# A change to a kernel

A Trainium2 kernel in Tile. Each change is traced through the code before it is run; then its result is given, and at the end why.

## The inputs

From the reference program:

~~~python
kernel_name = 'mk_seq_preln_d1_jaxref_r4_86b858'
def setup_inputs(seed: int=0):
    np.random.seed(seed)
    _w = jnp.asarray
    def _L0_attn_setup():
        import math
        import jax, jax.numpy as jnp
        import numpy as np
        N_EMBD = 256
        N_HEAD = 16
        HEAD_DIM = N_EMBD // N_HEAD
        def alibi_slopes(n_heads):
            start = 2.0 ** (-2.0 ** (-(math.log2(n_heads) - 3)))
            return np.array([start * start ** i for i in range(n_heads)], dtype=np.float32)
        key = jax.random.key(seed)
        k1, k2, k3 = jax.random.split(key, 3)
        B, T, C = (2, 512, N_EMBD)
        x = jax.random.normal(k1, (B, T, C), dtype=jnp.float32)
        w_attn = jax.random.normal(k2, (3 * C, C), dtype=jnp.float32) * (1.0 / math.sqrt(C))
        w_proj = jax.random.normal(k3, (C, C), dtype=jnp.float32) * (1.0 / math.sqrt(C))
        return {'x': x, 'w_attn': w_attn, 'w_proj': w_proj}
    _L0_attn_in = _L0_attn_setup()
    def _L0_ffn_setup():
        import jax, jax.numpy as jnp
        import numpy as np
        H = 16
        E = 8
        EPS = 1e-05
        def _layernorm(x, g, b):
            mu = jnp.mean(x, axis=-1, keepdims=True)
            var = jnp.mean(jnp.square(x - mu), axis=-1, keepdims=True)
            return (x - mu) * jax.lax.rsqrt(var + EPS) * g + b
        key = jax.random.key(seed)
        T, B, C = (256, 8, 256)
        ks = jax.random.split(key, 12)
        s = 0.02
        return {'x': jax.random.normal(ks[0], (T, B, C), jnp.float32), 'in_proj_w': jax.random.normal(ks[1], (3 * C, C), jnp.float32) * s, 'in_proj_b': jnp.zeros((3 * C,), jnp.float32), 'out_w': jax.random.normal(ks[2], (C, C), jnp.float32) * s, 'out_b': jnp.zeros((C,), jnp.float32), 'ln1_g': jnp.ones((C,), jnp.float32), 'ln1_b': jnp.zeros((C,), jnp.float32), 'router_w': jax.random.normal(ks[3], (E, C), jnp.float32) * s, 'router_b': jnp.zeros((E,), jnp.float32), 'w1': jax.random.normal(ks[4], (E, C, C), jnp.float32) * s, 'b1': jnp.zeros((E, C), jnp.float32), 'w2': jax.random.normal(ks[5], (E, C, C), jnp.float32) * s, 'b2': jnp.zeros((E, C), jnp.float32), 'ln2_g': jnp.ones((C,), jnp.float32), 'ln2_b': jnp.zeros((C,), jnp.float32)}
    _L0_ffn_in = _L0_ffn_setup()
    _d = {'L0_attn_x': _L0_attn_in['x'], 'L0_attn_w_attn': _L0_attn_in['w_attn'], 'L0_attn_w_proj': _L0_attn_in['w_proj'], 'L0_ffn_in_proj_w': _L0_ffn_in['in_proj_w'], 'L0_ffn_in_proj_b': _L0_ffn_in['in_proj_b'], 'L0_ffn_out_w': _L0_ffn_in['out_w'], 'L0_ffn_out_b': _L0_ffn_in['out_b'], 'L0_ffn_ln1_g': _L0_ffn_in['ln1_g'], 'L0_ffn_ln1_b': _L0_ffn_in['ln1_b'], 'L0_ffn_router_w': _L0_ffn_in['router_w'], 'L0_ffn_router_b': _L0_ffn_in['router_b'], 'L0_ffn_w1': _L0_ffn_in['w1'], 'L0_ffn_b1': _L0_ffn_in['b1'], 'L0_ffn_w2': _L0_ffn_in['w2'], 'L0_ffn_b2': _L0_ffn_in['b2'], 'L0_ffn_ln2_g': _L0_ffn_in['ln2_g'], 'L0_ffn_ln2_b': _L0_ffn_in['ln2_b']}
    _x0 = _d['L0_attn_x']
    _d['L0_attn_x'] = jax.random.normal(jax.random.fold_in(jax.random.key(seed), 1), (4, 1024, 256), dtype=_x0.dtype)
    del _x0
    return _d
~~~

## The kernel

This version passes the check below. Parts that the changes do not touch are left out, as marked.

~~~python
import math
from contextlib import ExitStack
import concourse.bass as bass
import concourse.tile as tile
from concourse import mybir
from concourse._compat import with_exitstack
F32 = mybir.dt.float32
BF16 = mybir.dt.bfloat16
I32 = mybir.dt.int32
AF = mybir.ActivationFunctionType
ALU = mybir.AluOpType
AX = mybir.AxisListType
PSUM = bass.MemoryType.PSUM
P = 128
B, T, C = 4, 1024, 256
H, D, E = 16, 16, 8
S = 32
G = H // 4
NT = T // P
CC = C // P
QC = 512
EPS = 1e-5
W = 256
PC = W // P
NC = T // W
VD = D + 1
VS = (H - 1) * VD + S + 1
PARTS = ((0, 1, 2, 3, 4, 5), (6, 7))
NOWHERE = 1 << 20
STEEP = -400.0
MASKED = -1e30
LEAST, MOST = 1e-15, 1e15
X_BUFS = 10
N_PROBS = 7
TURNED = 2
EARLY = 5
KQ_BUFS = 2
D_SLOT, E_SLOT = 5.6, 2.5
EXP_ZERO = -126 * math.log(2.0)
IDENT, MASK_Q, MASK_K, K_ROWS, SLOPES, Q_ROW, IOTA, EARLIER = (
    0, P, 2 * P, 3 * P, 3 * P + T, 3 * P + T + G, 3 * P + T + G + 1, 3 * P + T + G + 1 + E,
)
N_CONST = EARLIER + E * E
B_IN, B_OUT, G1, B1, G2, B2, RB = 0, 3 * C, 4 * C, 5 * C, 6 * C, 7 * C, 8 * C
N_ROWS = 8 * C + E
@with_exitstack
def general_layer(ctx: ExitStack, tc: tile.TileContext, x, wq, wk, wv, wp, w_in, w_out, w_r,
               w1, b1, w2, b2, rows, consts, pick, out):
    nc = tc.nc
    pool = lambda name, bufs, **k: tc.tile_pool(name=name, bufs=bufs, **k)
    keep = ctx.enter_context(pool("keep", 1))
    small = ctx.enter_context(pool("small", 4))
    con = keep.tile([P, N_CONST], F32, tag="con", name="con")
    xs = [keep.tile([P, NT, C], F32, tag=f"x{b}", name=f"x{b}") for b in range(B)]
# ... lines 55 to 61 left out
    def load(name, src, shape, engine=nc.sync, into=keep):
        t = into.tile(shape, F32, tag=name, name=name)
        engine.dma_start(t, src)
        return t
# ... lines 66 to 79 left out
    bf = keep.tile([P, 3 * P], BF16, tag="bf", name="bf")
# ... lines 81 to 83 left out
    pick_bf = keep.tile([E, E * P], BF16, tag="pick_bf", name="pick_bf")
    nc.vector.tensor_copy(pick_bf, pick_sb)
    eps = keep.tile([P, 1], F32, tag="eps", name="eps")
    nc.gpsimd.memset(eps, EPS)
    def row(at, n=C):
        return row_sb[:, at:at + n]
    def normalised(dst, src, n, name):
        stats = small.tile([P, NT, 6], F32, tag="stats", name=f"stats_{name}")
        mv = small.tile([P, NT, 2], F32, tag="mv", name=f"mv_{name}")
        rstd = small.tile([P, NT], F32, tag="rstd", name=f"rstd_{name}")
# ... lines 94 to 102 left out
    def flipped(dst, src, psum, tag, name, copy):
        for cc in range(CC):
            pt = psum.tile([P, QC], F32, tag=tag, name=f"{name}_{cc}")
            for i in range(4):
                nc.tensor.transpose(
                    pt[:, i * P:(i + 1) * P], src[:, i, cc * P:(cc + 1) * P], ident
                )
            copy(dst[:, cc], pt)
    with first as part:
# ... lines 112 to 114 left out
        ps_s = part.enter_context(pool("ps_s", 3, space=PSUM))
        ps_v = part.enter_context(pool("ps_v", 1, space=PSUM))
        ps_m = part.enter_context(pool("ps_m", 1, space=PSUM))
        values, lowest = [], []
        for n in range(2):
            v = pad.tile([P, NT, H, S], F32, tag=f"v{n}", name=f"v{n}")
# ... lines 121 to 123 left out
            m = pad.tile([P, NT, P], F32, tag=f"low{n}", name=f"low{n}")
# ... lines 125 to 127 left out
        def prepare(b):
            xt = act.tile([P, CC, T], F32, tag="xt", name=f"xt_{b}")
            turned[b] = xt
            for hf in range(2):
                xn = act.tile([P, half, C], F32, tag="xn", name=f"xn_{b}_{hf}")
# ... lines 133 to 141 left out
            for i in range(NT):
                pm = ps_m.tile([P, QC], F32, tag="m", name=f"vp_{b}_{i}")
# ... lines 144 to 154 left out
        def largest(b, g):
            name = f"{b}_{g}"
            xt = turned[b]
            qt = heads.tile([P, T], F32, tag="q", name=f"q_{name}")
            kt = heads.tile([P, T], F32, tag="k", name=f"k_{name}")
            for hf in range(T // QC):
                at = slice(hf * QC, (hf + 1) * QC)
                for w, t in ((wq_sb, qt), (wk_sb, kt)):
                    pm = ps_m.tile([P, QC], F32, tag="m", name=f"qkp_{name}")
# ... lines 164 to 179 left out
            part_low = small.tile([P, 2, NT, 4], F32, tag="part_low", name=f"low_{name}")
            nc.gpsimd.memset(part_low[:, 1, :half], 3e38)
            for i in range(NT):
                for c in range(i // half + 1):
                    own = c == i // half
                    width = (i % half + 1) * P if own else QC
                    for pair in range(2):
                        ps = ps_s.tile([P, 2, QC], F32, tag="s", name=f"sq_{name}")
# ... lines 188 to 208 left out
            for hf in range(2):
                pm = ps_m.tile([P, QC], F32, tag="m", name=f"mp_{name}")
# ... lines 211 to 218 left out
        def attend(b, g, ys):
# ... lines 220 to 222 left out
            for c in range(T // QC):
                n_k = half * (c + 1)
                pv = ps_v.tile([P, QC], F32, tag="v", name=f"pv_{name}")
                def weigh(kb, off, pair, pt):
                    for j in range(2):
                        h = 2 * pair + j
                        nc.tensor.matmul(
                            pv[h * S:(h + 1) * S, off:], vt[:, kb, 4 * g + h], pt[:, j, off:],
                            start=kb == 0, stop=kb == n_k - 1,
                        )
                waiting = []
                for kb in range(n_k):
                    own = kb >= half * c
                    off = (kb - half * c) * P if own else 0
                    for pair in range(2):
                        ps = ps_s.tile([P, 2, QC], F32, tag="s", name=f"sk_{name}")
# ... lines 239 to 248 left out
                        pt = probs.tile([P, 2, QC], F32, tag="p", name=f"p_{name}")
# ... lines 250 to 256 left out
                yt = act.tile([P, QC], F32, tag="yt", name=f"yt_{name}")
                nc.scalar.copy(yt, pv)
                pm = ps_m.tile([P, 4, 4, S], F32, tag="m", name=f"yp_{name}")
# ... lines 260 to 263 left out
                share = small.tile([P, 4, 4], F32, tag="share", name=f"share_{name}")
# ... lines 265 to 274 left out
        def project(b, ys):
            for c in range(T // QC):
                yc = act.tile([P, CC, QC], F32, tag="yc", name=f"yc_{b}_{c}", bufs=1)
                flipped(yc, ys[c], ps_m, "m", f"ycp_{b}_{c}", nc.vector.tensor_copy)
                for i in range(half):
                    pm = ps_m.tile([P, QC], F32, tag="m", name=f"op_{b}_{c}")
# ... lines 281 to 287 left out
        def ahead(b, g):
            if b < B:
                if g == 0:
                    yield from prepare(b)
                yield from largest(b, g)
        def steps(gen, n):
            for _ in range(n):
                if next(gen, gen) is gen:
                    return
        steps(ahead(0, 0), 1000)
        for b in range(B):
            ys = [
                act.tile([P, half, C], F32, tag="ys", name=f"ys_{b}_{c}", bufs=3)
# ... lines 301 to 308 left out
    with ExitStack() as part:
# ... lines 310 to 315 left out
        w1_sb = wts.tile([P, E, CC, C], F32, tag="w1", name="w1")
        w2_sb = wts.tile([P, E, CC, C], F32, tag="w2", name="w2")
# ... lines 318 to 321 left out
        def wide(a):
            return a.unsqueeze(1).to_broadcast([P, B] + list(a.shape)[1:])
        state = [dict() for _ in range(NT)]
        def front(i):
            st = state[i]
            u = act.tile([P, B, C], F32, tag="u", name=f"u_{i}", bufs=1)
            normalised(lambda t: u[:, t], lambda t: xs[t][:, i], B, f"u_{i}")
            ut = act.tile([P, CC, QC], F32, tag="ut", name=f"ut_{i}")
            flipped(ut, u, ps_t, "t", f"utp_{i}", nc.scalar.copy)
            nc.gpsimd.tensor_tensor(u, u, wide(row(B_OUT)), ALU.add)
            qkv = act.tile([P, B, 3 * C], F32, tag="qkv", name=f"qkv_{i}", bufs=1)
            for t in range(B):
                pq = ps_q.tile([P, 2 * QC], F32, tag="q", name=f"qkvp_{i}_{t}")
# ... lines 335 to 342 left out
            sc = act.tile([P, B, B, H], F32, tag="sc", name=f"sc_{i}")
            for t in range(B):
                pr = act.tile([P, B, C], F32, tag="pr", name=f"pr_{i}_{t}")
# ... lines 346 to 350 left out
            top = small.tile([P, B, H], F32, tag="top", name=f"top_{i}")
# ... lines 352 to 355 left out
            tot = small.tile([P, B, H], F32, tag="tot", name=f"tot_{i}")
# ... lines 357 to 359 left out
            ctx_ = act.tile([P, B, C], F32, tag="ctx", name=f"ctx_{i}", bufs=1)
            for t in range(B):
                pr = act.tile([P, B, C], F32, tag="pr", name=f"pv_{i}_{t}")
# ... lines 363 to 372 left out
            ct = act.tile([P, CC, QC], F32, tag="ut", name=f"ct_{i}")
            flipped(ct, ctx_, ps_t, "t", f"ctp_{i}", nc.scalar.copy)
            for t in range(B):
                pm = ps_t.tile([P, QC], F32, tag="t", name=f"ao_{i}_{t}")
# ... lines 377 to 382 left out
            h = act.tile([P, B, C], F32, tag="h", name=f"h_{i}")
# ... lines 384 to 387 left out
            ht = act.tile([P, CC, QC], F32, tag="ht", name=f"ht_{i}")
            flipped(ht, h, ps_t, "t", f"htp_{i}", nc.scalar.copy)
            pm = ps_t.tile([P, QC], F32, tag="t", name=f"rp_{i}")
# ... lines 391 to 396 left out
            key = small.tile([P, B, E], F32, tag="key", name=f"key_{i}")
            best = small.tile([P, B], F32, tag="best", name=f"best_{i}")
# ... lines 399 to 405 left out
            before = act.tile([P, B, E, E], F32, tag="before", name=f"before_{i}", bufs=1)
            equal = act.tile([P, B, E, E], F32, tag="equal", name=f"equal_{i}", bufs=1)
# ... lines 408 to 416 left out
            rank = small.tile([P, B, E], F32, tag="rank", name=f"rank_{i}")
# ... lines 418 to 422 left out
            hot = small.tile([P, B, E], BF16, tag="hot", name=f"hot_{i}")
            nc.vector.tensor_tensor(hot, iota, each_e(best), ALU.is_equal)
            pm = ps_t.tile([P, QC], F32, tag="t", name=f"hp_{i}")
# ... lines 426 to 429 left out
            hot_t = act.tile([E, QC], F32, tag="hot_t", name=f"hot_t_{i}")
            hot_bf = act.tile([E, QC], BF16, tag="hot_bf", name=f"hot_bf_{i}")
# ... lines 432 to 435 left out
        def experts(i):
# ... lines 437 to 439 left out
            for e in range(E):
                pb = ps_t.tile([P, QC], F32, tag="t", name=f"pick_{i}_{e}")
# ... lines 442 to 444 left out
                he = act.tile([P, CC, QC], F32, tag="he", name=f"he_{i}_{e}", bufs=E)
                for fc in range(CC):
                    ph = ps_h.tile([P, QC], F32, tag="h", name=f"hid_{i}_{e}_{fc}")
# ... lines 448 to 452 left out
                    ge = act.tile([P, QC], F32, tag="ge", name=f"ge_{i}_{e}_{fc}", bufs=3)
# ... lines 454 to 459 left out
            for t in range(B):
                po = ps_o.tile([P, QC], F32, tag="o", name=f"moe_{i}_{t}")
# ... lines 462 to 472 left out
            o = act.tile([P, B, C], F32, tag="o", name=f"o_{i}", bufs=1)
# ... lines 474 to 492 left out
def fast_layer(ctx: ExitStack, tc: tile.TileContext, odd, x, wq, wk, wv, wp, w_in, w_out, w_r,
               w1, b1, w2, b2, rows, consts, pick, out):
    nc = tc.nc
    pool = lambda name, bufs, **k: tc.tile_pool(name=name, bufs=bufs, **k)
# ... lines 497 to 500 left out
    fact = ctx.enter_context(pool("fact", 1))
# ... lines 502 to 508 left out
    ps_s = attention.enter_context(pool("ps_s", 2, space=PSUM))
    ps_v = attention.enter_context(pool("ps_v", 1, space=PSUM))
    def const(name, shape, dtype=F32, into=keep):
        return into.tile(shape, dtype, tag=name, name=name)
    def load(name, src, shape, engine=nc.sync, into=keep):
        t = const(name, shape, into=into)
        engine.dma_start(t, src)
        return t
    def bank(name):
        return ps_m.tile([P, QC], F32, tag="m", name=name)
    batches = [(c, b) for c in range(NC) for b in range(B)]
    xs = {}
    def load_x(n):
        c, b = batches[n]
        t = xpool.tile([P, PC, C], F32, tag="x", name=f"x_{c}_{b}")
        nc.sync.dma_start(
            t, x[b].rearrange("(n p) c -> p n c", p=P)[:, PC * c:PC * (c + 1)]
        )
        xs[c, b] = t
# ... lines 528 to 531 left out
    slotted = fact.tile([P, 2, CC, G * P], F32, tag="qkv", name="slotted")
# ... lines 533 to 542 left out
    mask = fact.tile([P, P], F32, tag="sc", name="mask")
# ... lines 544 to 551 left out
    for k, at in enumerate((G1, B1, B_OUT)):
        nc.sync.dma_start(columns[:, k], rows[at:at + C].rearrange("(c p) -> p c", p=P))
    row_sb = load("rows", rows[G1:].partition_broadcast(P), [P, N_ROWS - G1])
    def row(at, n=C):
        return row_sb[:, at - G1:at - G1 + n]
    def wide(a):
        return a.unsqueeze(1).to_broadcast([P, B] + list(a.shape)[1:])
# ... lines 559 to 563 left out
    pos = fact.tile([P, T], F32, tag="pr", name="pos", bufs=2)
# ... lines 565 to 570 left out
    values = [const(f"v{n}", [P, NT, VS], into=pad) for n in range(2)]
# ... lines 572 to 590 left out
    slots = [const(f"slots{g}", [P, T + W], into=pad) for g in range(G)]
    def key_rows(g, lo, hi, engine):
        engine.tensor_scalar(
            slots[g][:, lo:hi], pos[:, lo:hi], k_by[:, g:g + 1], is_one, ALU.mult, ALU.add
        )
        if g == 0:
            for i in range(lo // P, hi // P):
                late = slots[g][:, i * P + P // 2:(i + 1) * P]
                engine.tensor_scalar(late, late, at_block[:, i:i + 1], None, ALU.add)
    def query_rows(c, g):
        qt = slots[g][:, T:]
        nc.vector.tensor_scalar(qt, q_pos, float(c * W), other, ALU.add, ALU.mult)
        nc.vector.tensor_scalar(qt, qt, at_row, q_by[:, g:g + 1], ALU.add, ALU.mult)
        if g == 0:
            for n in range(PC):
                early = qt[:, n * P:n * P + P // 2]
                i = PC * c + n
                nc.vector.tensor_scalar(early, early, steep[:, i:i + 1], None, ALU.add)
    def norm_stats(src, n, name, tag=""):
        stats = small.tile([P, B, 6], F32, tag="stats" + tag, name=f"stats_{name}")
        mv = small.tile([P, B, 2], F32, tag="mv" + tag, name=f"mv_{name}")
        rstd = small.tile([P, B], F32, tag="rstd" + tag, name=f"rstd_{name}")
        for i in range(n):
            nc.vector.bn_stats(stats[:, i], src(i))
            nc.vector.bn_aggr(mv[:, i], stats[:, i])
        nc.vector.tensor_scalar(rstd[:, :n], mv[:, :n, 1], EPS, None, ALU.add)
        return mv, rstd
    def norm_root(rstd, n):
        nc.gpsimd.tensor_tensor(
            rstd[:, :n], rstd[:, :n], minus_half.to_broadcast([P, n]), ALU.pow
        )
    def norm_apply(dst, src, n, mv, rstd, name, scalar=False):
        if scalar:
            shift = small.tile([P, B], F32, tag="shift", name=f"shift_{name}")
# ... lines 625 to 636 left out
    k_of = [dram.tile([C, T - W], F32, tag=f"k_{b}", name=f"k_{b}") for b in range(B)]
    v_of = [dram.tile([P, NT - PC, VS], F32, tag=f"v_{b}", name=f"v_{b}") for b in range(B)]
    y_of = [dram.tile([G, P, W], F32, tag=f"y_{n}", name=f"y_{n}") for n in range(len(batches))]
    r_of = [dram.tile([H, W], F32, tag=f"r_{n}", name=f"r_{n}") for n in range(len(batches))]
    sums = const("sums", [P, len(batches), H * W // P])
    wqk = const("wqk", [P, 2, CC, C], into=pad)
    held = {}
    def x_norm(n, stage):
        c, b = batches[n]
        src = lambda i: xs[c, b][:, i]
        if stage == 0:
            held["norm", n] = norm_stats(src, PC, f"x_{n}", "_x")
        elif stage == 1:
            norm_root(held["norm", n][1], PC)
        else:
            xn = act.tile([P, PC, C], F32, tag="xn", name=f"xn_{n}")
            norm_apply(lambda i: xn[:, i], src, PC, *held.pop(("norm", n)), f"x_{n}")
            held["xn", n] = xn
    def turn(n):
        xn = held.pop(("xn", n))
        xt = act.tile([P, CC, W], F32, tag="xt", name=f"xt_{n}", bufs=2)
        pm = bank(f"xtp_{n}")
        for cc in range(CC):
            for i in range(PC):
                nc.tensor.transpose(
                    pm[:, cc * W + i * P:cc * W + (i + 1) * P],
                    xn[:, i, cc * P:(cc + 1) * P], ident,
                )
        nc.scalar.copy(xt.rearrange("p c w -> p (c w)"), pm)
        held["xt", n] = xt
    def project_qk(n, half):
# ... lines 668 to 676 left out
        kq = act.tile([P, 2, W], F32, tag=f"kq{half}", name=f"kq_{n}_{half}", bufs=KQ_BUFS)
# ... lines 678 to 698 left out
    def load_values(n):
        c, b = batches[n]
        if c:
            nc.sync.dma_start(values[b % 2][:, :PC * c], v_of[b][:, :PC * c])
# ... lines 703 to 716 left out
    def score(n, g, r):
# ... lines 718 to 720 left out
        own = r == c
        width = W + P if own else 2 * W
        ps = [ps_s.tile([P, 2, QC], F32, tag="s", name=f"sk_{name}_{k}") for k in range(2)]
        for k in range(2):
            kb = 2 * r + k
            off = P if own and k else 0
            for h in range(4):
                rows_ = slice(h * S, (h + 1) * S)
# ... lines 729 to 733 left out
        for pair in range(2):
            pt = probs.tile([P, 2, QC], F32, tag="p", name=f"p_{name}_{pair}")
# ... lines 736 to 739 left out
        if own:
            for pt in pts:
# ... lines 742 to 745 left out
                )
        return pts
    def weigh(n, g, r, pts):
        c, b = batches[n]
        vt = values[b % 2]
        own = r == c
        if r == 0 and g % 2 == 0:
            held["pv"] = ps_v.tile([P, 2, W], F32, tag="v", name=f"pv_{n}_{g}")
        pv = held["pv"][:, g % 2]
        for k in range(2):
            off = P if own and k else 0
            for h in range(4):
                at = (4 * g + h) * VD
                nc.tensor.matmul(
                    pv[h * S:(h + 1) * S, off:W], vt[:, 2 * r + k, at:at + S],
                    pts[h // 2][:, h % 2, k * W:(k + 1) * W - off],
                    start=r == 0 and k == 0, stop=own and k == 1,
                )
        if own and g % 2:
            yt = ends.tile([P, 2, W], F32, tag="yt", name=f"yt_{n}_{g}", bufs=2)
            nc.scalar.copy(yt, held["pv"])
            nc.sync.dma_start(y_of[n][g - 1:g + 1].rearrange("g p w -> p g w"), yt)
    def heads_of(n):
        return y_of[n].rearrange("g p w -> (g p) w").rearrange("(h s) w -> h s w", s=S)
    def load_sums(n):
        part_of_row = W * H // P
        nc.sync.dma_start(
            sums[:, n], heads_of(n)[:, D].rearrange("h (k w) -> h k w", w=part_of_row)
        )
    def invert(n):
        inverse = small.tile([P, H * W // P], F32, tag="inverse", name=f"inverse_{n}", bufs=2)
        nc.vector.reciprocal(inverse, sums[:, n])
        nc.sync.dma_start(
            r_of[n].rearrange("h (k w) -> (h k) w", w=H * W // P), inverse
        )
    def load_y(n, direct=False):
        yc = ends.tile([P, CC, W], F32, tag="yc", name=f"yc_{n}", bufs=2)
        su = ends.tile([P, CC, W], F32, tag="su", name=f"su_{n}", bufs=2)
        some = P // D
        for cc in range(CC):
            at = slice(some * cc, some * (cc + 1))
            per_head = heads_of(n)[at, D:D + 1] if direct else r_of[n][at].unsqueeze(1)
            nc.sync.dma_start(su[:, cc], per_head.to_broadcast([some, D, W]))
            nc.sync.dma_start(yc[:, cc], heads_of(n)[at, :D])
        held["y", n] = yc, su
    def divide(n, direct=False):
        yc, su = held["y", n]
        if direct:
            nc.vector.reciprocal(su, su)
        nc.vector.tensor_tensor(yc, yc, su, ALU.mult)
    def project(n):
        yc, _ = held.pop(("y", n))
        pm = bank(f"op_{n}")
        for i in range(PC):
            for cc in range(CC):
                nc.tensor.matmul(
                    pm[:, i * C:(i + 1) * C], yc[:, cc, i * P:(i + 1) * P], wp_sb[:, cc],
                    start=cc == 0, stop=cc == CC - 1,
                )
        at = xs[batches[n]].rearrange("p n c -> p (n c)")
        nc.vector.tensor_tensor(at, at, pm, ALU.add)
    def numbered(name, shape, pattern, up=0, base=0, dtype=F32, into=keep):
        n = const(name + "_i", shape, I32, into)
        nc.gpsimd.iota(n, pattern=pattern, base=base, channel_multiplier=up)
        if dtype is I32:
            return n
        t = const(name, shape, dtype, into)
        nc.vector.tensor_copy(t, n)
        return t
    lower = const("lower", [P, P], BF16)
    ones_bf = const("ones_bf", [P, P], BF16)
    one_e = const("one_e", [P, E])
    b_bf = [const(f"b{k}_bf", [P, C], BF16) for k in (1, 2)]
    in_bf = const("in_bf", [P, 3 * C + E], BF16)
    out_bf = const("out_bf", [P, C + E], BF16)
    given = [const(f"given{n}", [P, 2 * C]) for n in range(EARLY)]
    def prepare():
        nc.vector.tensor_scalar(lower, mask, -1.0, None, ALU.is_lt)
        nc.vector.memset(ones_bf, 1.0)
        nc.vector.memset(one_e, 1.0)
        for t in b_bf + [in_bf, out_bf]:
            nc.vector.memset(t, 0.0)
        for t in given:
            nc.gpsimd.memset(t, 0.0)
    class Part:
        def __init__(self, n):
            self.n, self.blocks = n, PARTS[n]
            self.scatters, self.group, self.placed = [], f"scatters{n}", 0
            self.cap = len(self.blocks) * B * P
            self.n_full = self.cap // P
            self.n_tiles = self.n_full + E - 2
        def prepare(self):
# ... lines 838 to 842 left out
            self.routed = dram.tile([places, 2], I32, tag=f"routed{n}", name=f"routed{n}")
            nowhere = fact.tile([P, 2 * places // P], I32, tag="qkv", name=f"nowhere{n}")
            nc.gpsimd.memset(nowhere, NOWHERE)
            nc.sync.dma_start(self.routed.rearrange("(p n) o -> p (n o)", p=P), nowhere)
            self.token = const(f"token{n}", [P, B, 2], I32)
            for k, n_pos in enumerate((len(self.blocks) * P, T)):
                t = numbered(f"token{n}_{k}", [P, B], [[n_pos, B]], up=1,
                             base=k * self.blocks[0] * P, dtype=I32)
                nc.gpsimd.tensor_copy(self.token[:, :, k], t)
            self.rows_of = dram.tile([self.cap, 2 * C], F32, tag=f"rows{n}", name=f"rows{n}")
# ... lines 853 to 867 left out
            tiles = table("tiles", [P, E])
# ... lines 869 to 901 left out
    def prepare_biases(stage):
        if stage == 0:
            b1_rows = fact.tile([E, C], F32, tag="sc", name="b1_rows")
            nc.sync.dma_start(
                b1_rows.rearrange("e (c p) -> e c p", p=P),
                b1.rearrange("p (e c) -> e c p", c=CC),
            )
            b2_rows = fact.tile([E, C], F32, tag="ctx", name="b2_rows")
            nc.sync.dma_start(b2_rows, b2)
            of_rows = ((b1_rows, [(b_bf[0], 0, C)]), (b2_rows, [(b_bf[1], 0, C)]))
        else:
            b_row = fact.tile([1, 4 * C], F32, tag="ctx", name="b_row")
            nc.sync.dma_start(b_row, rows[B_IN:B_IN + 4 * C].unsqueeze(0))
            of_rows = (b_row, [(in_bf, 0, 3 * C), (out_bf, 3 * C, C)]),
        for src, out_of in of_rows:
            n, width = src.shape
            rest = fact.tile([n, width], F32, tag="pr", name="rest", bufs=2)
            nc.vector.tensor_copy(rest, src)
            pieces = fact.tile([n, 3, width], BF16, tag="turned", name="pieces", bufs=TURNED)
            for k in range(3):
                nc.vector.tensor_copy(pieces[:, k], rest)
                for three, lo, size in out_of:
                    nc.sync.dma_start(three[k * n:(k + 1) * n, :size], pieces[:, k, lo:lo + size])
                if k < 2:
                    nc.vector.tensor_tensor(rest, rest, pieces[:, k], ALU.subtract)
    router = {}
    def prepare_router(stage):
        gain, shift, b_out = (columns[:, k].unsqueeze(2) for k in range(3))
        if stage == 0:
            router["weigh"] = const("weigh", [P, CC, E])
            nc.vector.tensor_tensor(
                router["weigh"], w_r_sb, gain.to_broadcast([P, CC, E]), ALU.mult
            )
            nc.vector.tensor_copy(w_in_sb[:, :, 3 * C:], router["weigh"])
            router["turned"] = fact.tile([P, CC, C], F32, tag="ctx", name="turned_w")
            pm = bank("turned_w")
            for oc in range(CC):
                for ic in range(CC):
                    nc.tensor.transpose(
                        pm[:, oc * C + ic * P:oc * C + (ic + 1) * P],
                        w_out_sb[:, ic, oc * P:(oc + 1) * P], ident,
                    )
            nc.scalar.copy(router["turned"].rearrange("p c f -> p (c f)"), pm)
            flat = router["flat"] = fact.tile(
                [P, 3, CC, P], F32, tag="turned", name="flat", bufs=TURNED
            )
            nc.vector.memset(flat[:, 0], 1.0)
            nc.vector.tensor_copy(flat[:, 1], b_out.to_broadcast([P, CC, P]))
            nc.vector.tensor_copy(flat[:, 2], shift.to_broadcast([P, CC, P]))
            return
        weigh_, flat, turned_w = router["weigh"], router["flat"], router["turned"]
        pm = bank("router")
        for ic in range(CC):
            for oc in range(CC):
                nc.tensor.matmul(
                    pm[:, ic * E:(ic + 1) * E], turned_w[:, oc, ic * P:(ic + 1) * P],
                    weigh_[:, oc], start=oc == 0, stop=oc == CC - 1,
                )
        for k, w in enumerate((weigh_, weigh_, w_r_sb)):
            for cc in range(CC):
                nc.tensor.matmul(
                    pm[:, (CC + k) * E:(CC + k + 1) * E], flat[:, k, cc], w[:, cc],
                    start=cc == 0, stop=cc == CC - 1,
                )
        nc.vector.tensor_copy(
            w_out_sb[:, :, C:], pm[:, :CC * E].rearrange("p (c e) -> p c e", e=E)
        )
        told = const("told", [P, 3, E])
        nc.vector.tensor_copy(
            told, pm[:, CC * E:(CC + 3) * E].rearrange("p (k e) -> p k e", e=E)
        )
        nc.vector.tensor_tensor(told[:, 2], told[:, 2], row(RB, E), ALU.add)
        router.update(total=told[:, 0], b_out=told[:, 1], rest=told[:, 2])
    def front(i, fact, more, last):
# ... lines 976 to 984 left out
        u_ = fact.tile([P, B, C + E], F32, tag="u", name=f"u_{i}", bufs=1 + more)
        u = u_[:, :, 0:C]
        norm_apply(lambda t: u[:, t], at_x, B, mv, rstd, f"u_{i}", scalar=last)
        def for_later(t):
            nc.vector.tensor_tensor(at_x(t), at_x(t), row(B2), ALU.add)
            nc.sync.dma_start(rows_of[:, t, C:2 * C], at_x(t))
        def flipped(src, name):
            dst = fact.tile(
                [P, CC, QC], F32, tag="turned", name=f"{name}_{i}", bufs=TURNED if more else 2
            )
            for cc in range(CC):
# ... lines 996 to 1000 left out
                if cc and not last:
                    nc.vector.tensor_copy(dst[:, cc], pt)
                else:
                    nc.scalar.copy(dst[:, cc], pt)
            return dst
        yield "D", 2.4
        ut = flipped(u, "ut")
# ... lines 1008 to 1010 left out
        left_x[i // PC] += 1
        yield "DQ" if more else "D", 2.8
        qkv = fact.tile([P, B, 3 * C + E], F32, tag="qkv", name=f"qkv_{i}")
        for t in range(B):
            for lo, hi in ((0, QC), (QC, 3 * C + E)):
                pq = bank(f"qkvp_{i}_{t}")[:, :hi - lo]
                for cc in range(CC):
# ... lines 1018 to 1020 left out
                    )
                nc.tensor.matmul(pq, ones_bf, in_bf[:, lo:hi], start=False, stop=True)
                if lo and not last:
                    nc.vector.tensor_copy(qkv[:, t, lo:hi], pq)
                else:
                    nc.scalar.copy(qkv[:, t, lo:hi], pq)
            if t < B - 1:
                yield "d", 2.8
# ... lines 1029 to 1032 left out
        sc = fact.tile([P, B, B, H], F32, tag="sc", name=f"sc_{i}")
        for t in range(B):
            yield "E", 2.4
            pr = fact.tile([P, B, C], F32, tag="pr", name=f"pr_{i}_{t}", bufs=2)
            nc.vector.tensor_tensor(pr, wide(qkv[:, t, 0:C]), qkv[:, :, C:2 * C], ALU.mult)
            nc.vector.tensor_reduce(
                sc[:, t], pr.rearrange("p s (h d) -> p s h d", d=D), AX.X, ALU.add
            )
        yield "E", 1.1
        over_s = lambda a: a.rearrange("p t s h -> p t h s")
        top = small.tile([P, B, H], F32, tag="top", name=f"top_{i}", bufs=1)
        each_s = lambda a: a.unsqueeze(2).to_broadcast([P, B, B, H])
        nc.vector.tensor_reduce(top, over_s(sc), AX.X, ALU.max)
        nc.vector.tensor_tensor(sc, sc, each_s(top), ALU.subtract)
        nc.scalar.activation(sc, sc, AF.Exp, scale=1.0 / math.sqrt(D))
        yield "P", 1.6
        tot = small.tile([P, B, H], F32, tag="tot", name=f"tot_{i}", bufs=1)
        nc.vector.tensor_reduce(tot, over_s(sc), AX.X, ALU.add)
        nc.vector.reciprocal(tot, tot)
        nc.vector.tensor_tensor(sc, sc, each_s(tot), ALU.mult)
        ctx_ = fact.tile([P, B, C], F32, tag="ctx", name=f"ctx_{i}")
        for t in range(B):
            yield "E", 2.3
            pr = fact.tile([P, B, C], F32, tag="pr", name=f"pv_{i}_{t}", bufs=2)
            nc.vector.tensor_tensor(
                pr.rearrange("p s (h d) -> p s h d", d=D),
                qkv[:, :, 2 * C:3 * C].rearrange("p s (h d) -> p s h d", d=D),
                sc[:, t].unsqueeze(3).to_broadcast([P, B, H, D]),
                ALU.mult,
            )
            nc.vector.tensor_tensor(pr[:, 0:2], pr[:, 0:2], pr[:, 2:4], ALU.add)
            nc.vector.tensor_tensor(ctx_[:, t], pr[:, 0], pr[:, 1], ALU.add)
        if more:
            held.pop(("qkv",))
        yield "D", 2.4
        ct = flipped(ctx_, "ct")
        yield "D", 1.8
        for t in range(B):
            pm = bank(f"ao_{i}_{t}")[:, :C + E]
            for cc in range(CC):
# ... lines 1073 to 1075 left out
                )
            nc.tensor.matmul(pm, ones_bf, out_bf, start=False, stop=True)
            nc.vector.tensor_tensor(u_[:, t], u_[:, t], pm, ALU.add)
            if t == 1:
                yield "d", 1.8
        yield "E", 2.6
        taken = small.tile([P, B, E], F32, tag="taken", name=f"taken_{i}", bufs=2)
# ... lines 1083 to 1088 left out
        key = small.tile([P, B, E], F32, tag="key", name=f"key_{i}", bufs=2)
        best = small.tile([P, B], F32, tag="best", name=f"best_{i}", bufs=2)
# ... lines 1091 to 1099 left out
        before = fact.tile([P, B, E, E], F32, tag="before", name=f"before_{i}")
        equal = fact.tile([P, B, E, E], F32, tag="equal", name=f"equal_{i}")
        their = key.unsqueeze(2).to_broadcast([P, B, E, E])
# ... lines 1103 to 1111 left out
        rank = small.tile([P, B, E], F32, tag="rank", name=f"rank_{i}", bufs=2)
# ... lines 1113 to 1117 left out
        hot = small.tile([P, B, E], BF16, tag="hot", name=f"hot_{i}", bufs=2)
# ... lines 1119 to 1138 left out
        to = small.tile([P, B], I32, tag="to", name=f"to_{i}")
        with nc.allow_low_precision(reason="whole numbers below 2**24"):
            nc.vector.tensor_reduce(to, rank, AX.X, ALU.add)
        here = small.tile([P, E], F32, tag="here", name=f"here_{i}")
        nc.vector.tensor_reduce(here, hot.rearrange("p t e -> p e t"), AX.X, ALU.add)
        nc.vector.tensor_tensor(part.so_far, part.so_far, here, ALU.add)
        me = small.tile([P, B, 2], I32, tag="me", name=f"me_{i}")
# ... lines 1146 to 1166 left out
    class Tile:
        def __init__(self, part, j):
            self.part, self.j, self.name = part, j, f"{part.n}_{j}"
        def find(self):
# ... lines 1171 to 1176 left out
            self.who = small.tile([P, 2], I32, tag="who", name=f"who_{self.name}", bufs=24)
            read = nc.sync.dma_start(self.who, part.routed[bass.ds(first, P), :])
            for ins in part.scatters:
                tc.add_manual_dep(
# ... lines 1181 to 1186 left out
        def gather(self, hx):
            part = self.part
            self.hx = hx
            nc.gpsimd.indirect_dma_start(
                out=self.hx, out_offset=None, in_=part.rows_of[:, :],
                in_offset=bass.IndirectOffsetOnAxis(ap=self.who[:, 0:1], axis=0),
                bounds_check=part.cap - 1, oob_is_err=False,
            )
        def turn(self, src, name):
            pt = late["ps"].tile([P, CC, P], F32, tag="t", name=f"{name}p_{self.name}", bufs=2)
            for cc in range(CC):
                nc.tensor.transpose(pt[:, cc], src[:, cc * P:(cc + 1) * P], ident)
            t = late["work"].tile([P, CC, P], F32, tag=name, name=f"{name}_{self.name}")
            nc.scalar.copy(t, pt)
            return t
        def layer(self, po, src, w, b, with_=None):
            for cc in range(CC):
                nc.tensor.matmul(
                    po, src[:, cc], w[:, bass.ds(self.at + cc * C, C)],
                    start=cc == 0, stop=False,
                )
            if with_ is not None:
                nc.tensor.matmul(po, ident, with_, start=False, stop=False)
            sel = self.part.chosen[:, self.j:self.j + 1].to_broadcast([P, P])
            nc.tensor.matmul(po, sel, b, start=False, stop=True)
        def stages(self):
            work, j, name = late["work"], self.j, self.name
            mt = self.turn(self.hx[:, :C], "mt")
            yield
            self.at = nc.values_load(
                self.part.at_w[0:1, j:j + 1], engines=[mybir.EngineType.PE],
                min_val=0, max_val=(E - 2) * CC * C,
                skip_runtime_bounds_check_because="an expert is 1 to E - 1",
            )
            ph = late["ps"].tile([P, C], F32, tag="h", name=f"hid_{name}")
            self.layer(ph, mt, late["w1"], b_bf[0])
            ge = work.tile([P, C], F32, tag="ge", name=f"ge_{name}")
            nc.scalar.activation(ge, ph, AF.Gelu)
# ... lines 1225 to 1227 left out
            if late["n_oe"] % 2 == 0:
                late["oe"] = late["ps"].tile([P, 2, C], F32, tag="o", name=f"oe_{name}", bufs=2)
            self.v = late["oe"][:, late["n_oe"] % 2]
            late["n_oe"] += 1
            self.layer(self.v, gt, late["w2"], b_bf[1], self.hx[:, :C])
    def finish_tiles(two):
        n, name = len(two), two[0].name
# ... lines 1235 to 1238 left out
        for k, t in enumerate(two):
            o = late["work"].tile([P, C], F32, tag="o", name=f"o_{t.name}", bufs=4)
# ... lines 1241 to 1259 left out
    class Experts:
        def __init__(self):
            self.step, self.found, self.fetched = 0, [], []
            self.n_fetched = self.n_finished = 0
            self.under_way, self.done, self.finishing = [], [], []
# ... lines 1265 to 1277 left out
        def left(self):
            return (len(tiles_to_do) + len(self.found) + len(self.fetched)
                    + len(self.under_way) + len(self.done) + len(self.finishing))
        def advance(self):
# ... lines 1282 to 1303 left out
        def __init__(self, stages):
            self.stages, self.slot, self.was = stages, -9, None
            self.next()
        def next(self):
            self.kind = next(self.stages, "end")
            if self.kind != "end":
                self.kind, self.cost = self.kind
    queue, running = [], []
    slot = [0]
    to_load, left_x = [], [0] * NC
    def load_next():
        while to_load and (
            to_load[0] < X_BUFS or left_x[(to_load[0] - X_BUFS) // B] == PC
        ):
            load_x(to_load.pop(0))
    def start_fronts():
        while queue and len(running) < 2:
            running.append(Running(queue.pop(0)))
    def take_E(cost=0.0, most=E_SLOT):
        slot[0] += 1
        start_fronts()
        for it in list(running):
            if it.kind in ("E", "P") and it.slot < slot[0] - (it.kind == "P"):
                if cost and cost + it.cost > most:
                    continue
                cost += it.cost
                it.slot, it.was = slot[0], "E"
                it.next()
                if it.kind == "end":
                    running.remove(it)
    def take_D(cost):
        slot[0] += 1
        for it in list(running):
            while it.kind[0] in "Dd":
                if it.kind == "DQ" and ("qkv",) in held:
                    break
                if it.kind != "d" or it.slot < slot[0]:
                    if it.slot >= slot[0] - (it.was == "E"):
                        break
                if cost and cost + it.cost > D_SLOT:
                    break
                if it.kind == "DQ":
                    held["qkv",] = True
                cost += it.cost
                it.slot, it.was = slot[0], "D"
                it.next()
# ... lines 1350 to 1353 left out
    of_E, of_D = {}, {}
    def at_E(k, what):
        of_E.setdefault(k, []).append(what)
    def at_D(k, cost, what):
        of_D.setdefault(k, []).append((cost, what))
    def slots_of(n, half):
        return lambda: [fill_slots(n, 2 * half + k) for k in range(2)]
    for n, (c, b) in enumerate(batches):
        q = begins[n - 1] if n else -2
        e = begins[n + 1]
        if n > 2:
            at_E(2 * begins[n - 3], lambda n=n: to_load.append(n))
        for k in range(3):
            at_E(2 * q - 7 + k, lambda n=n, k=k: x_norm(n, k))
        at_D(q - 2, 0.9, lambda n=n: turn(n))
        at_D(q, 1.7, lambda n=n: project_qk(n, 0))
        at_D(q + 1, 1.7, lambda n=n: project_qk(n, 1))
        at_D(q + 2, 1.7, lambda n=n: value(n))
        if n > 1:
            at_E(2 * q + 1, lambda n=n: load_values(n))
        if n < n_batch - 1:
            at_E(2 * e + 3, lambda n=n: load_sums(n))
            at_E(2 * e + 5, lambda n=n: invert(n))
            at_E(2 * e + 6, lambda n=n: load_y(n))
            at_E(2 * e + 9, lambda n=n: divide(n))
            at_D(e + 5, 1.7, lambda n=n: project(n))
        if b == B - 1 and c < NC - 1:
            at_E(2 * e + 11, lambda c=c: queue.extend(
                front(PC * c + i, fact, 1, False) for i in range(PC)
            ))
    def more_rows():
        nc.vector.tensor_scalar(q_by, q_by, -4.0, at_row, ALU.mult, ALU.add)
        for g in range(G):
            query_rows(0, g)
    def clear_values():
        for v in values:
            nc.gpsimd.memset(v, 0.0)
            nc.gpsimd.memset(
                v[:, :, 0:H * VD].rearrange("p n (h d) -> p n h d", d=VD)[:, :, :, D:VD], 1.0
            )
    at_E(-8, more_rows)
    at_E(-4, clear_values)
    for g in range(G):
        at_E(-8, lambda g=g: key_rows(g, 0, W, nc.vector if g else nc.gpsimd))
        at_E(1 + g, lambda g=g: key_rows(g, W, T, nc.vector if g else nc.gpsimd))
    at_E(-2, lambda: [fill_slots(0, g) for g in range(2)])
    at_E(-1, lambda: [fill_slots(0, g) for g in range(2, G)])
    at_E(4, prepare)
    for k, p in enumerate(parts):
        at_E(6 + 2 * k, p.prepare)
    at_E(10, lambda: prepare_biases(0))
    at_E(11, lambda: prepare_biases(1))
    at_D(6, 1.0, lambda: prepare_router(0))
    at_D(7, 1.5, lambda: prepare_router(1))
    def E_slot(k, most=E_SLOT):
        for what in of_E.pop(k, ()):
            what()
        load_next()
        take_E(0.0, most)
        if parts[0].placed == len(PARTS[0]):
            experts.fetch()
    def D_slot(p):
        todo = of_D.pop(p, ())
        for _, what in todo:
            what()
        take_D(sum(cost for cost, _ in todo))
    nc.scalar.copy(
        wqk[:, 0].rearrange("p c (h d) -> p (c h) d", d=D),
        slotted[:, 0].rearrange("p c (h s) -> p (c h) s", s=S)[:, :, :D],
    )
    nc.gpsimd.tensor_copy(
        wqk[:, 1].rearrange("p c (h d) -> p (c h) d", d=D),
        slotted[:, 1].rearrange("p c (h s) -> p (c h) s", s=S)[:, :, :D],
    )
# ... lines 1428 to 1431 left out
    rounds = [
        (n, g, r) for n, (c, b) in enumerate(batches) for g in range(G) for r in range(c + 1)
    ]
    waiting, to_fill = [], []
    def score_next(k):
        n, g, r = rounds[k]
        waiting.append((n, g, r, score(n, g, r)))
        if r == batches[n][0] and n < n_batch - 1:
            to_fill.append((n + 1, g))
    def fill():
        while to_fill:
            fill_slots(*to_fill.pop(0))
# ... lines 1444 to 1456 left out
    attention.close()
    tail = ctx.enter_context(pool("tail", 1))
    work = ctx.enter_context(pool("work", 2))
    ps_x = ctx.enter_context(pool("ps_x", 1, space=PSUM))
    fact_2 = ctx.enter_context(pool("fact_2", 1))
    w1_sb = const("w1", [P, E - 1, CC, C], into=tail)
    w2_sb = const("w2", [P, E - 1, CC, C], into=tail)
# ... lines 1464 to 1483 left out
    queue.extend(
        front(PC * (NC - 1) + k, f, 1 - k, True) for k, f in enumerate((fact, fact_2))
    )
    good = ends.tile([P, n_batch * H * W // P], F32, tag="yc", name="good", bufs=2)
    n_good = small.tile([P, 1], F32, tag="n_good", name="n_good")
    n_bad = small.tile([P, 1], BF16, tag="n_bad", name="n_bad")
    def check_sums():
        flat = sums.rearrange("p a b -> p (a b)")
        nc.vector.tensor_scalar(good, flat, LEAST, None, ALU.is_ge)
        nc.vector.scalar_tensor_tensor(good, flat, MOST, good, ALU.is_le, ALU.mult)
        nc.vector.tensor_reduce(n_good, good, AX.X, ALU.add)
        nc.vector.tensor_scalar(
            n_bad, n_good, -1.0, float(n_batch * H * W // P), ALU.mult, ALU.add
        )
    at_E(2 * p + 30, check_sums)
    while queue or running or experts.left() or of_E or of_D:
        p += 1
# ... lines 1501 to 1510 left out
def tile_layer(ctx: ExitStack, tc: tile.TileContext, *args):
    nc = tc.nc
    flag = ctx.enter_context(tc.tile_pool(name="flag", bufs=1))
    odd = flag.tile([P, 1], I32, tag="odd", name="odd")
    fast_layer(tc, odd, *args)
    again = nc.values_load(
        odd[0:1, 0:1], min_val=0, max_val=1,
        skip_runtime_bounds_check_because="a comparison's result",
    )
    with tc.If(again > 0):
        general_layer(tc, *args)
def _constants():
# ... lines 1523 to 1539 left out
    pick = np.repeat(np.eye(E, dtype=np.float32), P, axis=1)
    return con, pick
def kernel(**inputs):
    import numpy as np
# ... lines 1544 to 1546 left out
    def turned(w):
        return w.T.reshape(CC, P, -1).transpose(1, 0, 2)
    def slotted(w):
        wide = np.zeros((H, S, C), w.dtype)
        wide[:, :D] = w.reshape(H, D, C)
        return turned(wide.reshape(H * S, C))
    w_attn = a["L0_attn_w_attn"]
    con, pick = _constants()
    arrays = {
        "x": a["L0_attn_x"],
        "wq": slotted(w_attn[:C]),
        "wk": slotted(w_attn[C:2 * C]),
        "wv": turned(w_attn[2 * C:]),
        "wp": turned(a["L0_attn_w_proj"]),
# ... lines 1561 to 1576 left out
    args = [
        nc.dram_tensor(k, v.shape, mybir.dt.from_np(v.dtype), kind="ExternalInput").ap()
        for k, v in arrays.items()
    ]
    args.append(nc.dram_tensor("out_0_dram", (B, T, C), F32, kind="ExternalOutput").ap())
    with tile.TileContext(nc) as tc:
        tile_layer(tc, *args)
    r = run_bass_kernel_spmd(nc, [arrays], core_ids=[0])
    return r.results[0]["out_0_dram"]
~~~

## The check

Each version is built for the chip and then run in the instruction-level simulator with its race detector on. The run must end, and the outputs must be finite and agree with the reference within bounds. A version can fail by a data race, a semaphore race, a deadlock, NaN or inf, wrong values, a read of memory that it has not written, or a refusal by the build. The simulator fills memory that was never written with NaN and refuses most reads of bytes that still belong to an earlier tile. Tile gives a tile its slot at its first write; tiles of one tag take their slots in the order in which the code first writes them, while other ready work may be reordered; a deadlock over slots is found when the kernel is built. The race detector takes semaphore waits and drains, with what follows from them, as order. Queue order serves between TensorE's matmuls and transposes, except in the row-tile case below; on another engine it does not order a compute instruction's write after an earlier compute instruction's read, whatever the distance. It also counts as data races, when nothing orders them, two engines on one PSUM bank and 32-partition quadrant, reads included; two matmuls from different row tiles of one tiling mode into one bank and quadrant; and two Pool instructions in which different Q7 cores both read or both write the same 16 partitions, the cores being counted from each operand's start partition. A wait on an engine's compute instruction covers its earlier compute instructions. Most reads of SBUF or PSUM bytes last written under another tensor's name are refused, padding included.

## Change 1, to the kernel above

~~~diff
--- before.py
+++ after.py
@@ -901,18 +901,21 @@
     tiles_to_do = []
     def prepare_biases(stage):
         if stage == 0:
-            b1_rows = fact.tile([E, C], F32, tag="sc", name="b1_rows")
+            b1_rows = fact.tile([E, C], F32, tag="equal", name="b1_rows")
             nc.sync.dma_start(
                 b1_rows.rearrange("e (c p) -> e c p", p=P),
                 b1.rearrange("p (e c) -> e c p", c=CC),
             )
-            b2_rows = fact.tile([E, C], F32, tag="ctx", name="b2_rows")
+            b2_rows = fact.tile([E, C], F32, tag="before", name="b2_rows")
             nc.sync.dma_start(b2_rows, b2)
-            of_rows = ((b1_rows, [(b_bf[0], 0, C)]), (b2_rows, [(b_bf[1], 0, C)]))
-        else:
             b_row = fact.tile([1, 4 * C], F32, tag="ctx", name="b_row")
             nc.sync.dma_start(b_row, rows[B_IN:B_IN + 4 * C].unsqueeze(0))
-            of_rows = (b_row, [(in_bf, 0, 3 * C), (out_bf, 3 * C, C)]),
+            held["biases"] = (
+                (b1_rows, [(b_bf[0], 0, C)]), (b2_rows, [(b_bf[1], 0, C)]),
+                (b_row, [(in_bf, 0, 3 * C), (out_bf, 3 * C, C)]),
+            )
+            return
+        of_rows = held["biases"][stage - 1:stage]
         for src, out_of in of_rows:
             n, width = src.shape
             rest = fact.tile([n, width], F32, tag="pr", name="rest", bufs=2)
@@ -1385,14 +1388,21 @@
         nc.vector.tensor_scalar(q_by, q_by, -4.0, at_row, ALU.mult, ALU.add)
         for g in range(G):
             query_rows(0, g)
-    def clear_values():
-        for v in values:
-            nc.gpsimd.memset(v, 0.0)
-            nc.gpsimd.memset(
-                v[:, :, 0:H * VD].rearrange("p n (h d) -> p n h d", d=VD)[:, :, :, D:VD], 1.0
-            )
+    def clear_values(v):
+        nc.gpsimd.memset(v, 0.0)
+        nc.gpsimd.memset(
+            v[:, :, 0:H * VD].rearrange("p n (h d) -> p n h d", d=VD)[:, :, :, D:VD], 1.0
+        )
+    def compact_weights():
+        for k, copy in enumerate((nc.scalar.copy, nc.gpsimd.tensor_copy)):
+            copy(
+                wqk[:, k].rearrange("p c (h d) -> p (c h) d", d=D),
+                slotted[:, k].rearrange("p c (h s) -> p (c h) s", s=S)[:, :, :D],
+            )
+    clear_values(values[0])
+    at_E(-10, lambda: clear_values(values[1]))
+    at_E(-9, compact_weights)
     at_E(-8, more_rows)
-    at_E(-4, clear_values)
     for g in range(G):
         at_E(-8, lambda g=g: key_rows(g, 0, W, nc.vector if g else nc.gpsimd))
         at_E(1 + g, lambda g=g: key_rows(g, W, T, nc.vector if g else nc.gpsimd))
@@ -1401,10 +1411,10 @@
     at_E(4, prepare)
     for k, p in enumerate(parts):
         at_E(6 + 2 * k, p.prepare)
-    at_E(10, lambda: prepare_biases(0))
-    at_E(11, lambda: prepare_biases(1))
-    at_D(6, 1.0, lambda: prepare_router(0))
-    at_D(7, 1.5, lambda: prepare_router(1))
+    for k, at in enumerate((3, 13, 15, 17)):
+        at_E(at, lambda k=k: prepare_biases(k))
+    at_D(9, 1.0, lambda: prepare_router(0))
+    at_D(10, 1.5, lambda: prepare_router(1))
     def E_slot(k, most=E_SLOT):
         for what in of_E.pop(k, ()):
             what()
@@ -1417,14 +1427,6 @@
         for _, what in todo:
             what()
         take_D(sum(cost for cost, _ in todo))
-    nc.scalar.copy(
-        wqk[:, 0].rearrange("p c (h d) -> p (c h) d", d=D),
-        slotted[:, 0].rearrange("p c (h s) -> p (c h) s", s=S)[:, :, :D],
-    )
-    nc.gpsimd.tensor_copy(
-        wqk[:, 1].rearrange("p c (h d) -> p (c h) d", d=D),
-        slotted[:, 1].rearrange("p c (h s) -> p (c h) s", s=S)[:, :, :D],
-    )
     for p in range(-6, 0):
         E_slot(2 * p)
         D_slot(p)
~~~

### Trace

1. The hunks, in order.
   - Hunk 1, `prepare_biases`: stage 0 now only loads three tiles. `b1_rows` moves from `fact` tag "sc" to "equal", `b2_rows` from "ctx" to "before", and `b_row` stays on "ctx". All three go into `held["biases"]`, and stages 1 to 3 each convert one.
   - Hunk 2: `clear_values` takes one tile. `values[0]` is cleared before the loop and `values[1]` at E slot -10. The wqk copies become `compact_weights` at E slot -9.
   - Hunk 3: the bias stages run at E 3, 13, 15, 17. The router stages move from D 6, 7 to D 9, 10.
   - Hunk 4: the two copies into `wqk` before the `range(-6, 0)` loop go.

2. Slot order. The visible part of the lead-in loop is `E_slot(2 * p)`, `D_slot(p)`; the lines after it are left out. The passing code registers odd slots (`2 * q - 7`, `at_E(-1, ...)`, `at_E(11, ...)`), so odd slots are served. The final `while ... of_E or of_D` also requires every key to be popped. With p from -6, the keys -12 to -1 exist, so -10 and -9 are reached. Slot 17 is 2*8+1 and belongs to p = 8; D 9 belongs to p = 9.

3. Are the three bias tiles large enough for their slots, and the slots for them? `equal` and `before` in `front` are [P, 4, 8, 8] F32, which is 1024 bytes per partition; `b1_rows` and `b2_rows` are [8, 256] F32, also 1024. `b_row` is 4096 bytes, and `ctx_` [P, 4, 256] is 4096. The pool does not grow.

4. Slot "ctx", one buffer (`pool("fact", 1)`). Its visible first writes are `b_row` at E 3, `turned_w` at D 9, then `ctx_` in the fronts. Would `turned_w` wait for a read of `b_row` that is emitted later? The only read of `b_row` is `nc.vector.tensor_copy(rest, src)` in stage 3 at E 17, ahead of D 9. With the router left at D 6 there would have been a cycle, but it moved too. The wait of the scalar copy into `turned_w` is on an instruction already issued, and that one depends on its DMA and a `rest` slot. No cycle.

5. Slots "equal" and "before". The next visible users are the fronts. Those enter the queue at `2 * e + 11` for b == 3, c = 0. The definition of `begins` is left out; if it counts rounds, batch 4 begins at 16 and the slot is 43. `b1_rows` and `b2_rows` have their last reads at E 13 and E 15. Taking `begins` as 16 agrees with `rounds`, where each c = 0 batch has four. Reads precede the reuse.
   Whether the left-out setup lines put a tile on "ctx", "equal" or "before" that is read after E 3 cannot be seen. "sc" holds `mask`, read in `prepare` at E 4, and hunk 1 takes `b1_rows` away from that tag, so the early E 3 write does not land on it.

6. Stage indices. `held["biases"][stage - 1:stage]` gives [0:1], [1:2], [2:3] for stages 1, 2, 3. Each is a one-element tuple of (source, list), which `for src, out_of in of_rows` unpacks. The key "biases" is a plain string, which collides with none of "norm", "xn", "xt", "y", "pv" or ("qkv",). The lambda binds `k=k`; the loop name `at` replaces an earlier loop's value, and the printed helpers take `at` as a parameter or set it themselves.

7. Do the bf16 destinations get zeroed first? `prepare` at E 4 runs `nc.vector.memset(t, 0.0)` over `b_bf`, `in_bf`, `out_bf`; the first DMA into one of them comes at E 13. Stage 0 at E 3 touches none of them. The DMA rows are `k * n` to `(k + 1) * n`: 0..23 for n = 8 and 0..2 for n = 1, as before the change. A DMA landing after the memset is a dependence between tracked tiles, and Tile places the semaphore.

8. Slots "pr" and "turned", two buffers each. "pr": `pos`, then three `rest` tiles. `pos` is read by `key_rows`, last at E 4 (g = 3). The third `rest` needs the first `rest` released, whose last access is the third copy into `pieces` in its own stage. "turned": three `pieces`, then `flat` at D 9. The third `pieces` waits for DMAs out of the first, issued two stages before. `flat` is read by matmuls at D 10, before a front asks for another. Each wait points backward. The largest "turned" tile remains `pieces` at 1*3*1024*2 = 6144 bytes.

9. Router. Stage 0 at D 9 writes `w_in_sb[:, :, 3 * C:]` and stage 1 at D 10 writes `w_out_sb[:, :, C:]`; the visible readers are the fronts, after slot 43. Part preparation at E 6 and E 8 already ran before the old D 6, so it cannot need `router`. Each `bank(...)` is filled and evacuated inside its own stage, and neighbouring D 9 work (`project(0)` if `begins[1]` is 4) closes its bank before. The accumulation starts are unaltered.

10. `wqk` and `slotted`. Who reads `wqk` before E -9? `project_qk(0, 0)` is at D(q) = D(-2) with q = -2; `turn(0)` is at D -4 and does not use it. The body of `project_qk` is partly left out, but its first call follows -9 by position. `slotted` sits on "qkv"; the next visible tile there is `nowhere` at E 6, after the copies. The left-out setup writes `slotted` and already came before the old copies. The Pool copy is SBUF to SBUF and ScalarE does the other, the same engines and views as before.

11. `values`. `clear_values(values[0])` now precedes everything and `values[1]` follows at -10. `value(0)` is at D 0 and `load_values` begins with n = 2. Each tile still gets its zero memset and then the 1.0 columns, both on Pool over the same partitions and hence the same cores, with a tracked write-after-write. Both tiles are whole before any writer of values. The left-out 572 to 590 lines would matter only if they wrote `values`, yet the old clear at -4 would have erased that as well.

12. Weighing. No fault was found. The riskiest new access is `b_row` held in the single "ctx" buffer from E 3; it is closed by stage 3 at E 17 coming before `at_D(9, 1.0, lambda: prepare_router(0))`. What remains is an unseen setup tile on "ctx", "equal" or "before" with reads past E 3. The forecast is a pass.

Verdict before the run: it passes the check (chance of passing: 88 in 100).

### Result

The version passed the check. It also gave the right result on a Trainium2 chip.

## Why change 1 passed

A near version deadlocked:

~~~text
DeadlockException: Deadlock detected!
Tile turned_w_938 (needed by I-944, InstTensorCopy from kernel.py::947) is waiting for a slot of tag 'ctx' of pool 'fact' (bufs=1); all of that tag's slots are held by b_row_489.
Tile sk_3_2_0_0_1023 (needed by I-1025, InstMatmult from kernel.py::729) is waiting for a slot of tag 's' of pool 'ps_s' (bufs=2); all of that tag's slots are held by sk_3_1_0_0_961, sk_3_1_0_1_962.
If the tiles on a line above must be live at the same time, raise bufs= for their tag or give some of them another tag.
  line 1584, in kernel: with tile.TileContext(nc) as tc:
~~~

From that version to this one:

~~~diff
--- before.py
+++ after.py
@@ -1414,6 +1414,6 @@
     for k, at in enumerate((3, 13, 15, 17)):
         at_E(at, lambda k=k: prepare_biases(k))
-    at_D(6, 1.0, lambda: prepare_router(0))
-    at_D(7, 1.5, lambda: prepare_router(1))
+    at_D(9, 1.0, lambda: prepare_router(0))
+    at_D(10, 1.5, lambda: prepare_router(1))
     def E_slot(k, most=E_SLOT):
         for what in of_E.pop(k, ()):
~~~

The most exposed place is slot "ctx" of pool `fact`, opened by `pool("fact", 1)`. `b_row` is loaded there at E 3, and its only read, `nc.vector.tensor_copy(rest, src)`, is issued in stage 3 at E 17. `turned_w` takes the same tag. E 17 belongs to p = 8, so `at_D(9, 1.0, lambda: prepare_router(0))` puts the first write of `turned_w` after that read. The wait for the slot then points backward.

The near version kept `at_D(6, 1.0, lambda: prepare_router(0))`. D 6 comes before E 17, so the slot was wanted while the read that frees it was still to be issued. Its message says so: `turned_w_938` waits for a slot of 'ctx' with bufs=1, held by `b_row_489`.

The second line, `sk_3_2_0_0_1023` waiting for 's' of `ps_s`, is likely a consequence, with score work held up behind the blocked copy. The message does not spell out the links between the two. A possible link is the left-out work that reads `sk_3_1_0_0_961` and `sk_3_1_0_1_962`, if it stands on ScalarE behind the copy into `turned_w`.

The deciding rule comes from the code's `bufs` and the message: a one-buffer tag's holder must not have its last read wait, through data or an engine's fixed order, for work behind the next tile's first write. The passing version also ran correctly on the chip.

The trace in hindsight. No step that the verdict rests on is false, but the slot 43 of steps 5 and 9 is doubtful, as shown below. Step 4 decided it: it found `b_row` held from E 3 to its only read at E 17, put `turned_w` at D 9, and said that leaving the router at D 6 would make a cycle, which the near version's message bears out. Recounted: 17 = 2*8+1, so p = 8; `equal`, `before` and the bias rows are 1024 bytes, `b_row` and `ctx_` 4096, the largest "turned" tile 6144; 2*16+11 = 43, if `begins` counts rounds.

Step 5 left open a setup tile on "ctx", "equal" or "before" read past E 3, and took `begins` as a count of rounds. Steps 2, 10 and 11 also leaned on left-out lines. The pass settles the questions of left-out tiles and accesses as far as the check sees, but not the unit of `begins`. The near version's message speaks against a count of rounds: `turned_w_938`, made at D 6, is numbered next to `sk_3_1_0_0_961`, which by its name is round 13 (batch 3, group 1). That fits two rounds to each p, as does `begins[n - 1] if n else -2` with `value(0)` at D 0. Batch 4 would then begin at 8, the fronts would enter at 2*8+11 = 27, and `project(0)` would be at D 7. Slot 27 still comes after E 17 and D 10, so the conclusions of steps 5, 8 and 9 stand.

To carry over. When a tile's load is moved well ahead of its read on a one-buffer tag, list that tag's tiles in issue order and check that the last read of each is issued before the next one's first write, including tiles whose own stage the change did not need to touch.
